# A change to a kernel

A Trainium2 kernel in Tile for eight cores. Each change is traced through the code before it is run; then its result is given, and at the end why.

## The inputs

From the reference program:

~~~python
kernel_name = 'mk_seq_preln_d1_jaxref_r4_1d669d'
~~~

The reference program's inputs, by name, type and shape, before any split over the cores:

~~~text
L0_attn_x: bfloat16 [8, 1024, 256]
L0_attn_ln_g: bfloat16 [256]
L0_attn_ln_b: bfloat16 [256]
L0_attn_W_in: bfloat16 [256, 1024]
L0_attn_conv_w: bfloat16 [512, 1, 4]
L0_attn_conv_b: bfloat16 [512]
L0_attn_W_xproj: bfloat16 [512, 96]
L0_attn_W_dt: bfloat16 [64, 512]
L0_attn_b_dt: bfloat16 [512]
L0_attn_A_log: bfloat16 [512, 16]
L0_attn_D_param: bfloat16 [512]
L0_attn_W_out: bfloat16 [512, 256]
L0_ffn_Wg: bfloat16 [256, 8]
L0_ffn_bg: bfloat16 [8]
L0_ffn_W1: bfloat16 [8, 256, 512]
L0_ffn_b1: bfloat16 [8, 512]
L0_ffn_W2: bfloat16 [8, 512, 256]
L0_ffn_b2: bfloat16 [8, 256]
L0_ffn_gamma: bfloat16 [256]
L0_ffn_beta: bfloat16 [256]
~~~

## The kernel

This version passes the check below. Parts that the changes do not touch are left out, as marked.

~~~python
import contextlib
from concourse import mybir
from concourse.masks import make_identity
F = mybir.ActivationFunctionType
A = mybir.AluOpType
BF = mybir.dt.bfloat16
F32 = mybir.dt.float32
ET = mybir.EngineType
TCS = [256, 256, 256, 128, 128]
NCH = len(TCS)
OFF = [sum(TCS[:i]) for i in range(NCH)]
NTS = [t // 128 for t in TCS]
# ... lines 13 to 19 stand in the diff
EPS = 1e-5
def input_shard_spec():
    return {"L0_attn_x": (("core_a", "core_b", "hbm"), None, None)}
def kernel(tc, ins, outs):
    nc = tc.nc
    V, S, P, T = nc.vector, nc.scalar, nc.gpsimd, nc.tensor
    out = outs[0]
    p = {k.replace("L0_", ""): v for k, v in ins.items()}
    x = p["attn_x"]
    events = []
    def at(t, f, *a):
        events.append((t, len(events), f, a))
    with contextlib.ExitStack() as es:
        cst = es.enter_context(tc.sbuf_pool(name="cst", bufs=1))
        sb = es.enter_context(tc.sbuf_pool(name="sb", bufs=2))
        ps = es.enter_context(tc.psum_pool(name="ps", bufs=1))
        def mm():
            return ps.tile([128, 512], F32, name="mm", tag="m", bufs=6)
# ... lines 38 to 42 left out
        cwr = sb.tile([1, 2048], BF, name="cwr", tag="dg", bufs=4)
# ... lines 44 to 50 left out
        for nm, ap, eng in (("g", p["attn_ln_g"], nc.sync), ("b", p["attn_ln_b"], nc.sync), ("cb", p["attn_conv_b"], nc.scalar), ("bdt", p["attn_b_dt"], nc.sync), ("D", p["attn_D_param"], nc.sync)):
            k = ap.shape[0] // 128
            eng.dma_start(out=rows[r0:r0 + k, :], in_=ap[:].rearrange("(k q) -> k q", q=128))
# ... lines 54 to 63 left out
        I = cst.tile([128, 128], BF, name="I")
# ... lines 65 to 71 left out
        cws = sb.tile([128, 4, 512], BF, name="cws", tag="Cb", bufs=4)
# ... lines 73 to 87 left out
        st = [dict() for _ in range(NCH)]
# ... lines 89 to 91 left out
        def consts0():
# ... lines 93 to 96 left out
            make_identity(nc, I[:])
        at(-5.0, consts0)
        def warm(n):
            pt = ps.tile([128, 512], F32, name="acc", tag="acc", bufs=1)
            for i in range(n):
                T.matmul(pt[:], lhsT=nk[:, 0:128], rhs=nk[:], start=True, stop=True)
        def vecs():
            pr = mm()
            T.matmul(pr[:, 0:16], lhsT=rows[:, :], rhs=I[:16, :16], start=True, stop=True)
            V.tensor_copy(vec[:], pr[:, 0:16])
        def cwp(k):
            pt = mm()
            T.matmul(pt[:], lhsT=ones[:], rhs=cwr[:].rearrange("o (c k) -> o k c", k=4)[:, k, :], start=True, stop=True)
            S.activation(cws[:, k, :], pt[:], F.Copy)
# ... lines 111 to 113 left out
        def late_loads(after):
            def ld(name, shape, src):
                t = cst.tile(shape, BF, name=name)
                i = nc.sync.dma_start(out=t[:], in_=src)
# ... lines 118 to 125 left out
            ld("bg", [1, 8], p["ffn_bg"][:].rearrange("(a d) -> a d", a=1))
            ld("W1", [128, 8, 2, 512], p["ffn_W1"][:, :, :].rearrange("e (k q) f -> q e k f", q=128))
            ld("W2", [128, 8, 4, 256], p["ffn_W2"][:, :, :].rearrange("e (k q) f -> q e k f", q=128))
        def lateconst():
            V.tensor_copy(I2[:], I[:].rearrange("q (t o) -> q t o", o=1).broadcast_to([128, 128, 2]))
            P.tensor_scalar(sel[:], I[0:32, 0:32], 1.0 / 256, None, A.mult)
            P.tensor_copy(sel1[:], I[0:8, 0:8].rearrange("q (e o) -> q e o", o=1).broadcast_to([8, 8, 128]))
            for k in range(4):
                P.tensor_scalar(dD[:, k, :], I[:], col("D", k), None, A.mult)
        def w1fold(lo, hi):
            if lo == 0:
                cell["fold"] = mm()
                T.matmul(cell["fold"][:, 0:32], lhsT=W["b1"][:, :], rhs=sel[:], start=True, stop=False, skip_group_check=True)
            for j in range(4 * lo, 4 * hi):
                for kt in range(2):
                    T.matmul(cell["fold"][:, j:j + 1], lhsT=W["W1"][:, j // 4, kt, j % 4 * 128:(j % 4 + 1) * 128], rhs=nk[:, 0:1], start=False, stop=j == 31 and kt == 1, skip_group_check=True)
# ... lines 142 to 149 stand in the diff
            S.activation(vt[:], cell["fold2"][:32, 0:128], F.Copy)
            cell["vd"] = nc.dram_tensor("vdram", [32, 128], BF)
            nc.sync.dma_start(out=cell["vd"][:, :], in_=vt[:])
        def w1fold4(e):
            nc.gpsimd.dma_start(out=W["W1"][:, e, :, :], in_=cell["vd"][4 * e:4 * e + 4, :].rearrange("(p o a) f -> p o (a f)", p=1, o=1).broadcast_to([128, 2, 512]), accum_op=A.add)
        def pstat(lo, hi):
            for b in range(lo, hi):
                V.bn_stats(bs[:, b, :], xt[:, b, :])
# ... lines 158 to 166 stand in the diff
            for b in range(lo, hi):
                i = V.tensor_scalar(h[:, b, :], xt[:, b, :], q[:, 0, b:b + 1], qk[:, 0, b:b + 1], A.mult, A.add)
            return i
        def pxr(lo, hi):
            V.tensor_scalar(qk[:, 1, lo:hi], q[:, 1, lo:hi], 1.0, None, A.add)
            V.scalar_tensor_tensor(qk[:, 2, lo:hi], mv[:, lo:hi, 0], -1.0, q[:, 1, lo:hi], A.mult, A.mult)
            for b in range(lo, hi):
                V.tensor_scalar(xr[:, b, :], xt[:, b, :], qk[:, 1, b:b + 1], qk[:, 2, b:b + 1], A.mult, A.add)
        def phT(c, cell):
            pt = mm()
            for k in range(2):
                for b in range(2):
                    T.matmul(pt[:, k * 256 + b * 128:k * 256 + (b + 1) * 128], lhsT=h[:, 2 * c + b, k * 128:(k + 1) * 128], rhs=I[:], start=True, stop=True)
            cell["hT", c] = pt
        def phT2(c, cell):
            for k in range(2):
                V.tensor_scalar(hT[:, k, 4 + c * 256:260 + c * 256], cell["hT", c][:, k * 256:(k + 1) * 256], col("g", k), col("b", k), A.mult, A.add)
        def pu(c, kp, cell):
            pt = mm()
            t0 = c * 256
            for kk in range(2):
                k = 2 * kp + kk
                i = 0
                for tap in range(4):
                    for kt in range(2):
                        T.matmul(pt[:, kk * 256:(kk + 1) * 256], lhsT=Wc[tap][:, kt, k * 128:(k + 1) * 128], rhs=hT[:, kt, 1 + tap + t0:257 + tap + t0], start=i == 0, stop=i == 7)
                        i += 1
            cell["u", c, kp] = pt
        def pu2(c, kp, cell, func):
            for kk in range(2):
                k = 2 * kp + kk
                S.activation(u[:, k, c * 256:(c + 1) * 256], cell["u", c, kp][:, kk * 256:(kk + 1) * 256], func, bias=col("cb", k))
        def pz(c, kp, cell):
            pt = mm()
            for kk in range(2):
                k = 2 * kp + kk
                for kt in range(2):
                    T.matmul(pt[:, kk * 256:(kk + 1) * 256], lhsT=Win[:, kt, 512 + k * 128:512 + (k + 1) * 128], rhs=hT[:, kt, 4 + c * 256:260 + c * 256], start=kt == 0, stop=kt == 1)
            cell["z", c, kp] = pt
        def pz2(c, kp, cell, func):
            S.activation(z[:, 2 * kp:2 * kp + 2, c * 256:(c + 1) * 256], cell["z", c, kp][:].rearrange("q (k t) -> q k t", k=2), func)
        def pdbc(c, cell):
            ts = slice(c * 256, (c + 1) * 256)
# ... lines 210 to 216 stand in the diff
            cell["dbc", c], cell["pB", c] = pt, pb
        def pdbc2(c, cell):
            ts = slice(c * 256, (c + 1) * 256)
            dbc = sb.tile([96, 256], BF, name="dbc")
            V.tensor_copy(dbc[:], cell["dbc", c][:96, :256])
            V.tensor_copy(Bt[:, 2 * c:2 * c + 2, :], cell["pB", c][:, :32].rearrange("q (b n) -> q b n", n=16))
            cell["dbcs", c] = dbc
            nc.sync.dma_start(out=cdram[:, ts], in_=dbc[80:96, :])
        def pdt(c, kp, cell):
            pt = mm()
            for kk in range(2):
                k = 2 * kp + kk
                T.matmul(pt[:, kk * 256:(kk + 1) * 256], lhsT=Wdt[:, k * 128:(k + 1) * 128], rhs=cell["dbcs", c][0:64, :], start=True, stop=True)
            cell["dt", c, kp] = pt
        def pdt2(c, kp, cell, func):
            for kk in range(2):
                k = 2 * kp + kk
                S.activation(dl[:, k, c * 256:(c + 1) * 256], cell["dt", c, kp][:, kk * 256:(kk + 1) * 256], func, bias=col("bdt", k))
        def aneg():
            S.activation(Aneg[:], Alog[:], F.Exp)
        def aneg2():
            V.tensor_scalar(Aneg[:], Aneg[:], -1.0, None, A.mult)
        def q0(c):
            d = st[c]
            o, n = OFF[c], TCS[c]
            d["du"] = sb.tile([128, 4, 256], BF, name="du", bufs=1)
            d["duT"] = sb.tile([128, 2, 512], BF, name="duT")
            V.tensor_tensor(d["du"][:, :, :n], dl[:, :, o:o + n], u[:, :, o:o + n], A.mult)
        def qT(c, b):
            d = st[c]
            pt = mm()
            for k in range(4):
                T.matmul(pt[:, k * 128:(k + 1) * 128], lhsT=d["du"][:, k, b * 128:(b + 1) * 128], rhs=I[:], start=True, stop=True)
            d["pT", b] = pt
        def qT2(c, b):
            if c == 0 and b == 0:
                V.tensor_copy(st[c]["duT"][:, b, :], st[c]["pT", b][:])
            else:
                S.activation(st[c]["duT"][:, b, :], st[c]["pT", b][:], F.Copy)
        def qg(c, b, lo=0, hi=8):
            if lo == 0:
                st[c].setdefault("dg", {})[b] = sb.tile([128, 8, 128, 2], BF, name="dg", tag="dg", bufs=4)
            V.tensor_tensor(
                st[c]["dg"][b][:, lo:hi], I2[:].rearrange("q t (o l) -> q o t l", o=1).broadcast_to([128, hi - lo, 128, 2]),
                Bt[:, OFF[c] // 128 + b, 2 * lo:2 * hi].rearrange("q (h o l) -> q h o l", o=1, l=2).broadcast_to([128, hi - lo, 128, 2]), A.mult)
        def qa0(c):
            a0 = sb.tile([128, 4, NST], F32, name="a0")
            V.tensor_tensor(a0[:], Aneg[:], dl[:, :, OFF[c]:OFF[c] + 1].broadcast_to([128, 4, NST]), A.mult)
            st[c]["a0"] = a0
        def qa1(c):
            S.activation(st[c]["a0"][:], st[c]["a0"][:], F.Exp)
        def qC(c):
            n = TCS[c]
            w = 2048 // n
            st[c]["Cb"] = []
            for j in range(16 // w):
                t = sb.tile([128, 2048], BF, name="Cb", tag="Cb", bufs=4)
                nc.sync.dma_start(out=t[:].rearrange("q (n t) -> q n t", t=n), in_=cdram[w * j:w * j + w, OFF[c]:OFF[c] + n].rearrange("(a n) t -> a n t", a=1).broadcast_to([128, w, n]))
                st[c]["Cb"].append(t)
        NR = 12
        def un(c, i):
            return i // UPK[c], SPU[c] * (i % UPK[c])
        def sbegin(c):
            d = st[c]
            d["carry"] = sb.tile([128, 4, NST], BF, name="carry")
            d["yz"] = sb.tile([128, 4, 256], BF, name="yz")
            if c == 0:
                pairs = [cst.tile([128, 1024], BF, name=f"rg{i}") for i in range(NR // 2)]
                W["ring"] = [pairs[i // 2][:, i % 2 * 512:i % 2 * 512 + 512] for i in range(NR)]
                for t in pairs:
                    V.memset(t[:].rearrange("q (n t) -> q n t", n=4)[:, :, 0:1], 0.0)
                fl = [xt[:].rearrange("q b d -> q (b d)")[:, i * 1024:(i + 1) * 1024] for i in range(2)]
                fl += [w[:].rearrange("q k c -> q (k c)") for w in Wc] + [Win[:, i, :] for i in range(2)] + [hT[:, i, 0:1024] for i in range(2)]
                W["a34"] = fl + [t[:] for t in pairs]
        def sexp(c, i):
            k, n0 = un(c, i)
            n = TCS[c]
            if c == 3:
                a = W["a34"][i]
                for j in range(4):
                    S.activation(a.rearrange("q (h s t) -> q h s t", h=2, t=128)[:, :, j, 1:], dl[:, k, OFF[c]:OFF[c] + 256].rearrange("q (h t) -> q h t", t=128)[:, :, 1:], F.Exp, scale=Aneg[:, k, n0 + j:n0 + j + 1])
                S.activation(a.rearrange("q (s t) -> q s t", t=128)[:, :, 0:1], zz[:].rearrange("q (n o) -> q n o", o=1), F.Copy)
                return
            a = W["ring"][(GU[c] + i) % NR].rearrange("q (n t) -> q n t", t=n)
            for j in range(SPU[c]):
                S.activation(a[:, j, 1:], dl[:, k, OFF[c] + 1:OFF[c] + n], F.Exp, scale=Aneg[:, k, n0 + j:n0 + j + 1])
        def scorr(c, k):
            st[c]["corr", k] = sb.tile([128, NST], BF, name="corr")
            P.tensor_tensor(st[c]["corr", k][:], st[c]["a0"][:, k, :], st[c - 1]["carry"][:, k, :], A.mult)
        def sm(c, i):
# ... lines 307 to 310 left out
            for j in range(SPU[c]):
                for b in range(NTS[c]):
                    n = n0 + j
                    ops.append((j * TCS[c] + b * 128, 128, d["duT"][:, b, k * 128:(k + 1) * 128], d["dg"][b][:, n // 2, :, n % 2]))
                if c > 0:
                    ops.append((j * TCS[c], 1, I[:], d["corr", k][:, n0 + j:n0 + j + 1]))
            for jj, (o, wd, lt, rh) in enumerate(ops):
                T.matmul(m[:, o:o + wd], lhsT=lt, rhs=rh, start=jj == 0, stop=jj == len(ops) - 1, skip_group_check=True)
            d["m", i] = m
        def sscan(c, i):
# ... lines 321 to 323 left out
            if c < 3:
                V.tensor_tensor_scan(d["s", i // 4][:, i % 4, :], W["ring"][(GU[c] + i) % NR], d["m", i][:], 0.0, A.mult, A.add)
            else:
                V.tensor_tensor_scan(d["s", i // 4][:, i % 4, :], W["a34"][i][:, (c - 3) * 512:(c - 2) * 512], d["m", i][:], 0.0, A.mult, A.add)
        def sr(c, i):
            d = st[c]
            k, n0 = un(c, i)
            n = TCS[c]
            r = sb.tile([128, 512], BF, name="r", bufs=6)
            eng = V if (i % 8 == 5 and c == 0) or (c == NCH - 1 and i in (11, 13, 15)) else P
            o = n0 * n % 2048
            eng.tensor_tensor(r[:], d["s", i // 4][:, i % 4, :], d["Cb"][n0 * n // 2048][:, o:o + 512], A.mult)
            d["r", i] = r
            if i % 4 == 3 and c + 1 < NCH:
                lo = SPU[c] * (i // 4 * 4 % UPK[c])
                P.tensor_copy(d["carry"][:, k, lo:lo + 4 * SPU[c]], d["s", i // 4][:].rearrange("q a (n t) -> q (a n) t", t=n)[:, :, n - 1])
        def sy(c, i):
            d = st[c]
            k, n0 = un(c, i)
            n, g = TCS[c], SPU[c]
            if i % 16 == 0:
                d["y"] = ps.tile([128, 512], F32, name="y", tag="y", bufs=1)
                for e in range(g):
                    T.matmul(d["y"][:, e * n:(e + 1) * n], lhsT=dD[:, k + e, :], rhs=u[:, k + e, OFF[c]:OFF[c] + n], start=e == 0, stop=False, skip_group_check=True)
            for j in range(g):
                T.matmul(d["y"][:, (k % g) * n:(k % g + 1) * n], lhsT=I[:], rhs=d["r", i][:, j * n:(j + 1) * n], start=False, stop=i % 16 == 15 and j == g - 1, skip_group_check=True)
        def syz(c, kp):
            d = st[c]
            n, g = TCS[c], SPU[c]
            V.tensor_tensor(d["yz"][:, g * kp:g * kp + g, :n], d["y"][:].rearrange("q (k t) -> q k t", k=g), z[:, g * kp:g * kp + g, OFF[c]:OFF[c] + n], A.mult)
        def ln_stats(c, src):
            d = st[c]
            NT, n = NTS[c], TCS[c]
            b_ = sb.tile([128, 2, 6], F32, name="bst2")
            m_ = sb.tile([128, 2, 2], F32, name="mv2")
            d["lq"] = sb.tile([128, 2, 2], F32, name="lq")
            d["lm"] = m_
            for b in range(NT):
                V.bn_stats(b_[:, b, :], src(b))
# ... lines 363 to 368 stand in the diff
            NT, n = NTS[c], TCS[c]
            V.scalar_tensor_tensor(d["lq"][:, 1, :NT], d["lm"][:, :NT, 0], -1.0, d["lq"][:, 0, :NT], A.mult, A.mult)
        def m1(c):
            d = st[c]
            NT, n = NTS[c], TCS[c]
            pt = mm()
            for b in range(NT):
                o = pt[:, b * 256:(b + 1) * 256]
                for k in range(4):
                    T.matmul(o, lhsT=d["yz"][:, k, b * 128:(b + 1) * 128], rhs=W["Wout"][:, k, :], start=k == 0, stop=False)
                T.matmul(o, lhsT=I[:], rhs=xr[:, OFF[c] // 128 + b, :], start=False, stop=True)
            d["p1"] = pt
        def m1b(c):
            d = st[c]
            NT, n = NTS[c], TCS[c]
            d["x2"] = sb.tile([128, 2, 256], F32, name="x2", bufs=1)
            S.activation(d["x2"][:].rearrange("q b d -> q (b d)")[:, :NT * 256], d["p1"][:, :NT * 256], F.Copy)
        def m2(c):
            d = st[c]
            NT, n = NTS[c], TCS[c]
            d["xf"] = sb.tile([128, 2, 256], BF, name="xf")
            d["x2b"] = sb.tile([128, 2, 256], BF, name="x2b")
            for b in range(NT):
                if c < NCH - 1:
# ... lines 393 to 398 stand in the diff
            NT, n = NTS[c], TCS[c]
            pt = mm()
            for k in range(2):
                for b in range(NT):
                    T.matmul(pt[:, k * n + b * 128:k * n + (b + 1) * 128], lhsT=d["xf"][:, b, k * 128:(k + 1) * 128], rhs=I[:], start=True, stop=True)
            d["p3"] = pt
        def m3b(c):
            d = st[c]
            NT, n = NTS[c], TCS[c]
            d["xfT"] = sb.tile([128, 2, 256], BF, name="xfT")[:, :, :n]
            d["xfp"] = sb.tile([128, 2, 256], BF, name="xfp")[:, :, :n]
            if c < NCH - 1:
                S.activation(d["xfT"], d["p3"][:, :2 * n].rearrange("q (k t) -> q k t", k=2), F.Copy)
            else:
                V.tensor_copy(d["xfT"], d["p3"][:, :2 * n].rearrange("q (k t) -> q k t", k=2))
            S.activation(d["xfp"], d["p3"][:, :2 * n].rearrange("q (k t) -> q k t", k=2), F.Copy, bias=1.0)
        def m4(c):
            d = st[c]
            NT, n = NTS[c], TCS[c]
            pt = mm()
            for b in range(NT):
                for k in range(2):
                    T.matmul(pt[:, b * 8:b * 8 + 8], lhsT=d["xfT"][:, k, b * 128:(b + 1) * 128], rhs=W["Wg"][:, k, :], start=k == 0, stop=False)
                T.matmul(pt[:, b * 8:b * 8 + 8], lhsT=ones[:], rhs=W["bg"][:], start=False, stop=True)
            d["p4"] = pt
        def m4b(c):
            d = st[c]
            NT, n = NTS[c], TCS[c]
            nt = NT
# ... lines 428 to 435 left out
        def m4e(c):
            d = st[c]
            S.activation(d["ex"], d["ex"], F.Exp)
        def m4c(c):
            d = st[c]
            NT, n = NTS[c], TCS[c]
            nt = NT
            w = sb.tile([128, 2, 8], F32, name="w")[:, :nt]
            sm_ = sb.tile([128, 2, 1], F32, name="sm")[:, :nt]
# ... lines 445 to 450 left out
        def m5(c):
            d = st[c]
            NT, n = NTS[c], TCS[c]
            pw = mm()
            for b in range(NT):
                T.matmul(pw[:8, b * 128:(b + 1) * 128], lhsT=d["wb"][:, b, :], rhs=I[:], start=True, stop=True)
            d["pw"] = pw
        def m5b(c):
            d = st[c]
            NT, n = NTS[c], TCS[c]
            d["wT"] = sb.tile([8, 256], BF, name="wT")[:, :n]
            V.tensor_copy(d["wT"], d["pw"][:8, :n])
            if not QUICK[c]:
                dr = nc.dram_tensor(f"wdram{c}", [8, n], BF)
                nc.sync.dma_start(out=dr[:, :], in_=d["wT"])
                d["wB"] = sb.tile([128, 8, 256], BF, name="wB", bufs=1)[:, :, :n]
                nc.sync.dma_start(out=d["wB"], in_=dr[:, :].rearrange("(o e) t -> o e t", o=1).broadcast_to([128, 8, n]))
        def m6(c):
            d = st[c]
            NT, n = NTS[c], TCS[c]
            tag = "acc" if c < NCH - 1 else "y"
            d["acc"] = ps.tile([128, 512], F32, name=tag, tag=tag, bufs=1)
            for b in range(NT):
                o = d["acc"][:, b * 256:(b + 1) * 256]
                T.matmul(o, lhsT=d["wT"][:, b * 128:(b + 1) * 128], rhs=W["b2"][:], start=b == 0, stop=False, skip_group_check=True)
                T.matmul(o, lhsT=I[:], rhs=d["xf"][:, b, :], start=False, stop=False, skip_group_check=True)
        def wsel(c, e):
            n, g = TCS[c], SPU[c]
            pt = mm()
            for j in range(g):
                T.matmul(pt[:, j * n:(j + 1) * n], lhsT=sel1[:, e + j, :], rhs=st[c]["wT"], start=True, stop=True)
                st[c]["ws", e + j] = pt[:, j * n:(j + 1) * n]
            st[c]["wp", e] = pt
        def wselb(c, e):
            n, g = TCS[c], SPU[c]
            if e == 0:
                st[c]["wB"] = sb.tile([128, 8, 256], BF, name="wB", bufs=1)[:, :, :n]
            S.activation(st[c]["wB"][:, e:e + g, :], st[c]["wp", e][:].rearrange("q (j t) -> q j t", t=n), F.Copy)
        def mxe(c, e):
            d = st[c]
            n = TCS[c]
            xe = sb.tile([128, 2, 256], BF, name="xe", bufs=3)
            src = d["ws", e] if c == NCH - 1 else d["wB"][:, e, :]
            V.tensor_tensor(xe[:, :, :n], d["xfp"], src.rearrange("q (a t) -> q a t", a=1).broadcast_to([128, 2, n]), A.mult)
            d["xe", e] = xe
        def mw1(c, e, fp):
            d = st[c]
            n, g = TCS[c], SPU[c]
            pt = mm() if c < NCH - 1 or e % 2 else ps.tile([128, 512], F32, name="m", tag="m", bufs=6)
            for ff in range(g):
                fi = g * fp + ff
                for kt in range(2):
                    T.matmul(pt[:, ff * n:(ff + 1) * n], lhsT=W["W1"][:, e, kt, fi * 128:(fi + 1) * 128], rhs=d["xe", e][:, kt, :n], start=kt == 0, stop=kt == 1)
            d["ph", e, fp] = pt
        def mrelu(c, e, fp):
            d = st[c]
            hh = sb.tile([128, 512], BF, name="hh", bufs=4)
            if (c == NCH - 1 and e % 2):
                V.tensor_scalar(hh[:], d["ph", e, fp][:], 0.0, None, A.max)
            else:
                S.activation(hh[:], d["ph", e, fp][:], F.Relu)
            d["hh", e, fp] = hh
        def mw2(c, e, fp):
            d = st[c]
            n, g = TCS[c], SPU[c]
            last = e == 7 and fp == 4 // g - 1
            for b in range(NTS[c]):
                for ff in range(g):
                    T.matmul(d["acc"][:, b * 256:(b + 1) * 256], lhsT=d["hh", e, fp][:, ff * n + b * 128:ff * n + (b + 1) * 128], rhs=W["W2"][:, e, g * fp + ff, :], start=False, stop=last and b == NTS[c] - 1 and ff == g - 1, skip_group_check=True)
        def m9(c):
            d = st[c]
            NT, n = NTS[c], TCS[c]
            o = sb.tile([128, 2, 256], BF, name="o")
            d["o"] = o
            for b in range(NT):
                if c < NCH - 1:
                    S.activation(o[:, b, :], d["acc"][:, b * 256:(b + 1) * 256], F.Identity, scale=d["lq"][:, 0, b:b + 1], bias=d["lq"][:, 1, b:b + 1])
                else:
                    V.tensor_scalar(o[:, b, :], d["acc"][:, b * 256:(b + 1) * 256], d["lq"][:, 0, b:b + 1], d["lq"][:, 1, b:b + 1], A.mult, A.add)
        def m10(c):
            d = st[c]
            NT, n = NTS[c], TCS[c]
            o = d["o"]
            E = P if c < NCH - 1 else V
            E.tensor_tensor(o[:, :NT], o[:, :NT], W["gam"][:].rearrange("q (o d) -> q o d", o=1).broadcast_to([128, NT, 256]), A.mult)
            E.tensor_tensor(o[:, :NT], o[:, :NT], d["x2b"][:, :NT], A.add)
        def gather(c):
            d = st[c]
            NT, n = NTS[c], TCS[c]
            ev = sb.tile([128, 4096], BF, name="ev", bufs=1)[:, :8 * NT * 256].rearrange("q (r f) -> q r f", r=8)
            with tc.collective(replica_groups=[list(range(8))], shared_outs=[ev], sems=1) as cc:
                (recv,) = cc.sems
                cc.remote_dma_broadcast_einops(ev, d["o"][:].rearrange("q b d -> q (b d)")[:, :NT * 256], remote_sem=recv, repeat="R p f -> S p R f")
                cc.wait_inc(recv, 16, acquire=[ev])
            for b in range(NT):
                for hf in range(2 if c == NCH - 1 else 1):
                    w = 8 if c < NCH - 1 else 4
                    (nc.scalar if hf else nc.sync).dma_start(
                        out=out[hf * w:hf * w + w, OFF[c] + b * 128:OFF[c] + (b + 1) * 128, :].rearrange("r q d -> q r d"), in_=ev[:, hf * w:hf * w + w, b * 256:(b + 1) * 256])
        cell = {}
        at(-4.9, warm, 8)
        for k in range(4):
            at(-4.8 + .01 * k, cwp, k)
        at(-4.7, aneg)
# ... lines 555 to 560 stand in the diff
        at(-4.25, warm, 7)
        at(-3.84, aneg2)
        for i in range(8):
            at(-4.2 + 0.01 * i + (.2 if i > 3 else 0), wcmul, i)
        at(-4.1, phT2, 0, cell)
        at(-3.85, lateconst)
        for kp in range(2):
            at(-3.8 + .2 * kp, pu, 0, kp, cell)
            at(-3.7 + .2 * kp, pu2, 0, kp, cell, F.Silu)
        at(-3.2, pdbc, 0, cell)
        at(-3.15, pdbc2, 0, cell)
        for kp in range(2):
            at(-3.1 + .1 * kp, pdt, 0, kp, cell)
            at(-3.05 + .1 * kp, pdt2, 0, kp, cell, F.Softplus)
        at(-2.9, qC, 0)
# ... lines 576 to 694 stand in the diff
~~~

## The check

Each version is built for the chip and then run in the instruction-level simulator with its race detector on. The run must end, and the outputs must be finite and agree with the reference within bounds. A version can fail by a data race, a semaphore race, a deadlock, NaN or inf, wrong values, a read of memory that it has not written, or a refusal by the build. The simulator fills memory that was never written with NaN and refuses most reads of bytes that still belong to an earlier tile. Tile gives a tile its slot at its first write; tiles of one tag take their slots in the order in which the code first writes them, while other ready work may be reordered; a deadlock over slots is found when the kernel is built. The race detector takes semaphore waits and drains, with what follows from them, as order. Queue order serves between TensorE's matmuls and transposes, except in the row-tile case below; on another engine it does not order a compute instruction's write after an earlier compute instruction's read, whatever the distance. It also counts as data races, when nothing orders them, two engines on one PSUM bank and 32-partition quadrant, reads included; two matmuls from different row tiles of one tiling mode into one bank and quadrant; and two Pool instructions in which different Q7 cores both read or both write the same 16 partitions, the cores being counted from each operand's start partition. A wait on an engine's compute instruction covers its earlier compute instructions. Most reads of SBUF or PSUM bytes last written under another tensor's name are refused, padding included.

## Change 1, to the kernel above

~~~diff
--- before.py
+++ after.py
@@ -13,7 +13,7 @@
 SPU = [512 // t for t in TCS]
 UPK = [16 // k for k in SPU]
 NUS = [4 * k for k in UPK]
-QUICK = [False, True, True, True, True]
+QUICK = [True] * 5
 GU = [sum(NUS[:i]) for i in range(NCH + 1)]
 NST = 16
 SEQ = 1024
@@ -142,8 +142,10 @@
         def w1fold2():
             v = cst.tile([128, 32], BF, name="fv")
             S.activation(v[:], cell["fold"][:, 0:32], F.Copy)
-            pt = mm()
-            T.matmul(pt[:32, 0:128], lhsT=v[:], rhs=I[:], start=True, stop=True)
+            cell["fv"] = v
+        def w1fold2b():
+            pt = mm()
+            T.matmul(pt[:32, 0:128], lhsT=cell["fv"][:], rhs=I[:], start=True, stop=True)
             cell["fold2"] = pt
         def w1fold3():
             vt = cst.tile([32, 128], BF, name="fvt")
@@ -158,9 +160,11 @@
             for b in range(lo, hi):
                 V.bn_aggr(mv[:, b, :], bs[:, b, :])
             V.tensor_scalar(q[:, 0, lo:hi], mv[:, lo:hi, 1], 1.0 + EPS, EPS * EPS, A.mult, A.add)
+        def ppow(lo, hi):
             P.tensor_tensor(q[:, 0, lo:hi], q[:, 0, lo:hi], mhalf[:, :hi - lo], A.pow)
         def pq1(lo, hi):
             V.tensor_scalar(q[:, 1, lo:hi], mv[:, lo:hi, 1], EPS, None, A.add)
+        def pq1p(lo, hi):
             P.tensor_tensor(q[:, 1, lo:hi], q[:, 1, lo:hi], mhalf[:, :hi - lo], A.pow)
         def ph(lo, hi):
             V.scalar_tensor_tensor(qk[:, 0, lo:hi], mv[:, lo:hi, 0], -1.0, q[:, 0, lo:hi], A.mult, A.mult)
@@ -210,7 +214,7 @@
             pt = mm()
             for k in range(4):
                 T.matmul(pt[:96, :256], lhsT=Wxp[:, k, :], rhs=u[:, k, ts], start=k == 0, stop=k == 3)
-            pb = mm()
+            pb = pt[:, 256:288]
             for b in range(2):
                 for k in range(4):
                     T.matmul(pb[:, b * 16:(b + 1) * 16], lhsT=u[:, k, c * 256 + b * 128:c * 256 + (b + 1) * 128], rhs=Wxp[:, k, 64:80], start=k == 0, stop=k == 3)
@@ -363,6 +367,9 @@
             for b in range(NT):
                 V.bn_aggr(m_[:, b, :], b_[:, b, :])
             V.tensor_scalar(d["lq"][:, 0, :NT], m_[:, :NT, 1], EPS, None, A.add)
+        def ln_pow(c):
+            d = st[c]
+            NT, n = NTS[c], TCS[c]
             P.tensor_tensor(d["lq"][:, 0, :NT], d["lq"][:, 0, :NT], mhalf[:, :NT], A.pow)
         def ln_nb(c):
             d = st[c]
@@ -393,6 +400,9 @@
                     S.activation(d["xf"][:, b, :], d["x2"][:, b, :], F.Identity, scale=d["lq"][:, 0, b:b + 1], bias=d["lq"][:, 1, b:b + 1])
                 else:
                     V.tensor_scalar(d["xf"][:, b, :], d["x2"][:, b, :], d["lq"][:, 0, b:b + 1], d["lq"][:, 1, b:b + 1], A.mult, A.add)
+        def m2b(c):
+            d = st[c]
+            NT, n = NTS[c], TCS[c]
             P.tensor_tensor(d["x2b"][:, :NT], d["x2"][:, :NT], W["bet"][:].rearrange("q (o d) -> q o d", o=1).broadcast_to([128, NT, 256]), A.add)
         def m3(c):
             d = st[c]
@@ -555,6 +565,7 @@
         at(-4.6, pstat, 0, 2)
         def phf():
             late_loads(ph(0, 2))
+        at(-4.55, ppow, 0, 2)
         at(-4.5, phf)
         at(-4.4, vecs)
         at(-4.3, phT, 0, cell)
@@ -576,119 +587,223 @@
         at(-2.8, qg, 0, 0, 0, 8)
         at(-2.8, qg, 0, 1, 0, 3)
         at(-2.7, q0, 0)
-        at(0.05, qg, 0, 1, 3, 8)
         for b in range(2):
             at(-2.2 + .02 * b, qT, 0, b)
             at(-2.15 + .02 * b, qT2, 0, b)
         at(-2.1, sbegin, 0)
+        tasks = {}
+        def key(f, a):
+            return (f.__name__,) + tuple(v for v in a if isinstance(v, int))
+        def task(pr, eng, dur, f, *a, deps=(), acq=(), rel=(), lat=0.0, fset=None, lock=None, k=None):
+            k = k or key(f, a)
+            assert k not in tasks, k
+            tasks[k] = dict(pr=pr, eng=eng, dur=dur, f=f, a=a, deps=[d for d in deps if d], acq=acq, rel=rel, lat=lat, fset=fset, lock=lock)
+        free = dict(m=6, mlead=4, s=3, r=6, y=1, acc=1, hh=4, xe=3, wB=1, x2=1, du=0, duT=1, dg=2, corr=2, Cb=2)
         U = 1.5
         TT = [U * GU[c] for c in range(NCH + 1)]
-        L = U * 32
+        GRP = [0, 1, 2, 3, 3]
+        def unit(g):
+            c = max(j for j in range(NCH) if GU[j] <= g)
+            return c, g - GU[c]
         for c in range(NCH):
-            T0 = TT[c]
-            if c > 0:
-                at(T0 - 16 * U, sbegin, c)
-                for k in range(4):
-                    at(T0 + U * (UPK[c] * k - 3.2), scorr, c, k)
-            for i in range(NUS[c]):
+            T0, g, n = TT[c], GRP[c], NUS[c]
+            for k in range(4):
+                if c > 0:
+                    last = UPK[c] * (k + 1) - 1
+                    pk = [("sr", c - 1, i) for i in range(UPK[c - 1] * k, UPK[c - 1] * (k + 1)) if i % 4 == 3]
+                    task(T0 + U * (UPK[c] * k - 4), "Pool", .15, scorr, c, k, deps=[("qa1", c)] + pk, acq=["corr"])
+            for i in range(n):
                 t = T0 + U * i
-                if c < 4:
-                    at(max(t - U * (NR - 1.6), -2.0) if c < 3 else T0 + U * (1.25 * i - 9), sexp, c, i)
-                at(max(t - U * 2.6, -1.9), sm, c, i)
-                at(t, sscan, c, i)
-                at(t + 0.3, sr, c, i)
-                lag = U * (3.2 if c < NCH - 1 else max(1.8, 3.3 - .15 * i))
-                at(t + lag + (1.7 if i == 16 else 0.21 if i == 17 else 0), sy, c, i)
+                k = i // UPK[c]
+                if c < 3:
+                    gu = GU[c] + i - NR
+                    task(max(t - U * 10, -2.0 + .01 * i), "ACT", .8, sexp, c, i, fset="exp", deps=[("pdt2", g, k // 2) if g else None, ("sscan",) + unit(gu) if gu >= 0 else None])
+                elif c == 3:
+                    dp = [("pxr", 7, 8)] if i < 2 else [("pz", 3, 1), ("pu", 3, 1)] if i < 10 else [("sscan", 2, 21 + 2 * (i - 10)), ("sscan", 2, 20 + 2 * (i - 10))]
+                    task(T0 + U * (1.2 * i - 10), "ACT", 1.7, sexp, c, i, fset="exp", deps=dp + [("pdt2", 3, 0), ("pdt2", 3, 1)])
+                task(t - U * 2.6, "PE", .36, sm, c, i, acq=["m", "mlead"], rel=["corr"] if c and i % UPK[c] == UPK[c] - 1 else (), deps=([("qT2", c, b) for b in range(NTS[c])] if c else []) + [("qg", c, b) + ((3, 8) if c == 0 and b else ()) for b in range(NTS[c]) if c or (b == 1 and i % 8 > 2)] + [("scorr", c, k) if c else None])
+                if i == n - 1:
+                    tasks["sm", c, i]["rel"] = list(tasks["sm", c, i]["rel"]) + ["duT"] + ["dg"]
+                task(t, "DVE", 1.12, sscan, c, i, deps=[("sexp", min(c, 3), i), ("sm", c, i)], acq=["s"] if i % 4 == 0 else (), rel=["m", "mlead"])
+                onv = (i % 8 == 5 and c == 0) or (c == NCH - 1 and i in (11, 13, 15))
+                task(t + 0.3, "DVE" if onv else "Pool", .35 if onv else 1.11 + (.3 if i % 4 == 3 else 0), sr, c, i, deps=[("sscan", c, i), ("qC", c) if c else None] + [("sr", c, j) for j in (i - 1, i - 2, i - 3) if i % 4 == 3], acq=["r"], rel=(["s"] if i % 4 == 3 else []) + (["Cb"] if i == n - 1 else []))
+                task(t + 3, "PE", .3 + (.35 if i % 16 == 0 else 0), sy, c, i, deps=[("sr", c, i), ("sy", c, i - 1) if i else None], acq=["y"] if i % 16 == 0 else (), rel=["r"])
                 if i % 16 == 15:
-                    at(t + lag + (2.4 if i == 15 and c < 3 else 1.4), syz, c, i // 16)
+                    task(t + 3.2, "DVE", .6, syz, c, i // 16, deps=[("sy", c, i), ("pz2", g, 0), ("pz2", g, 1)], rel=["y"])
         def timeP(c, t):
-            at(t, phT, c, cell)
-            at(t + 1.2, phT2, c, cell)
+            task(t, "PE", .35, phT, c, cell, deps=[("ph", 2 * c, 2 * c + 2)], acq=["m"])
+            task(t + 1.2, "DVE", .92, phT2, c, cell, deps=[("phT", c)], rel=["m"])
             for kp in range(2):
-                at(t + 2.6 + 2.4 * kp, pu, c, kp, cell)
-                at(t + 8.0 + .01 * kp, pu2, c, kp, cell, F.Silu)
-                at(t + 7.2 + 1.4 * kp, pz, c, kp, cell)
-                at(t + 8.8 + .2 * kp, pz2, c, kp, cell, F.Silu)
-            at(t + 12.3, pdbc, c, cell)
-            at(t + 14.5, pdbc2, c, cell)
+                task(t + 2.6 + 2.4 * kp, "PE", 2.3, pu, c, kp, cell, deps=[("phT2", c), ("phT2", c - 1) if c > 1 else None], acq=["m"])
+                task(t + 6.0 + .01 * kp, "ACT", .72, pu2, c, kp, cell, F.Silu, deps=[("pu", c, 0), ("pu", c, 1), ("pz", c, 0)], rel=["m"], fset="silu", lock=("silu", c))
+                task(t + 5.0 + 1.4 * kp, "PE", .57, pz, c, kp, cell, deps=[("phT2", c)], acq=["m"])
+                task(t + 6.2 + .2 * kp, "ACT", .5, pz2, c, kp, cell, F.Silu, deps=[("pz", c, kp)], rel=["m"], fset="silu", lock=("silu", c))
+            task(t + 7.3, "PE", .75, pdbc, c, cell, deps=[("pu2", c, 0), ("pu2", c, 1)], acq=["m"])
+            task(t + 7.5, "DVE", .45, pdbc2, c, cell, deps=[("pdbc", c)], rel=["m"])
             for kp in range(2):
-                at(t + 15.7 + .5 * kp, pdt, c, kp, cell)
-                at(t + 17.5 + .01 * kp, pdt2, c, kp, cell, F.Softplus)
-        def timeQ(c, tC):
-            at(tC, qC, c)
-            T0 = TT[c]
-            at(T0 - 12, q0, c)
+                task(t + 7.7 + .5 * kp, "PE", .32, pdt, c, kp, cell, deps=[("pdbc2", c)], acq=["m"])
+                task(t + 8.5 + .01 * kp, "ACT", .72, pdt2, c, kp, cell, F.Softplus, deps=[("pdt", c, 0), ("pdt", c, 1)], rel=["m"], fset="softplus", lock=("sp", c))
+        def timeQ(c):
+            g, T0 = GRP[c], TT[c]
+            task(T0 - 20, "SP", 0, qC, c, deps=[("pdbc2", g)], acq=["Cb"], lat=7.0)
+            task(T0 - 12, "DVE", .6 if NTS[c] == 2 else .34, q0, c, deps=[("pdt2", g, 0), ("pdt2", g, 1)], acq=["du", "duT"])
             for b in range(NTS[c]):
-                at(T0 - 10.5 + .3 * b, qT, c, b)
-                at(T0 - 9 + .3 * b, qT2, c, b)
-                at(T0 - 11 + 3.2 * b, qg, c, b)
-            at(T0 - 10.0, qa0, c)
-            at(T0 - 8.0, qa1, c)
-        def z0():
-            for kp in range(2):
-                pz2(0, kp, cell, F.Silu)
-        at(0.1, pstat, 2, 4)
-        at(1.6, ph, 2, 4)
-        timeP(1, 3.0)
+                task(T0 - 11.5, "PE", .3, qT, c, b, deps=[("q0", c)], acq=["m"], rel=["du"] if b == NTS[c] - 1 else ())
+                task(T0 - 11, "ACT", .48, qT2, c, b, deps=[("qT", c, b)], rel=["m"])
+                task(T0 - 11 + 3 * b, "DVE", 1.14, qg, c, b, deps=[("pdbc2", g)], acq=["dg"] if b == 0 else ())
+            task(T0 - 10.0, "DVE", .14, qa0, c, deps=[("pdt2", g, 0), ("pdt2", g, 1)])
+            task(T0 - 9.5, "ACT", .2, qa1, c, deps=[("qa0", c)], fset="exp")
+        task(0.0, "DVE", .8, qg, 0, 1, 3, 8)
         for kp in range(2):
-            at(3.0 + 8.7 + .2 * kp, pz, 0, kp, cell)
-            at(3.0 + 9.1 + .2 * kp, pz2, 0, kp, cell, F.Silu)
-        at(12.1, pstat, 4, 8)
-        at(14.0, ph, 4, 8)
+            task(9.0, "PE", .57, pz, 0, kp, cell, acq=["m"])
+            task(9.5, "ACT", .5, pz2, 0, kp, cell, F.Silu, deps=[("pz", 0, kp)], rel=["m"], fset="silu", lock=("silu", 1))
+        for j in range(1, 4):
+            t = (0.1, 0.1, 8, 20)[j]
+            task(t, "DVE", .95, pstat, 2 * j, 2 * j + 2)
+            task(t, "Pool", .68, ppow, 2 * j, 2 * j + 2, deps=[("pstat", 2 * j, 2 * j + 2)])
+            task(t + .1, "DVE", .6, ph, 2 * j, 2 * j + 2, deps=[("ppow", 2 * j, 2 * j + 2)])
+        timeP(1, 1.0)
         timeP(2, 24.0)
-        timeQ(1, 20.0)
-        timeQ(2, TT[1] + 10)
-        timeQ(3, TT[2] + 20)
-        timeQ(4, TT[3] + 2)
-        at(30.0, pq1, 0, 8)
+        timeP(3, 50.0)
+        for c in range(1, NCH):
+            timeQ(c)
+        task(25, "DVE", .08, pq1, 0, 8, deps=[("pstat", 6, 8)])
+        task(25, "Pool", .7, pq1p, 0, 8, deps=[("pq1", 0, 8)])
         for b in range(8):
-            at(33.0 + U * b, (lambda b=b: pxr(b, b + 1)))
-        timeP(3, L + 1.0)
-        at(36.0, w1fold, 0, 8)
-        at(38.5, w1fold2)
-        at(40.0, w1fold3)
+            task(28.0 + U * b, "DVE", .4, pxr, b, b + 1, deps=[("pq1p", 0, 8)])
+        for j in range(8):
+            task(24.0 + j, "PE", .5, w1fold, j, j + 1, acq=["m"] if j == 0 else (), deps=[("w1fold", j - 1, j) if j else ("at", 20)])
+        task(34, "ACT", .13, w1fold2, deps=[("w1fold", 7, 8)], rel=["m"])
+        task(34, "PE", .1, w1fold2b, deps=[("w1fold2",)], acq=["m"])
+        task(34, "ACT", .2, w1fold3, deps=[("w1fold2b",)], rel=["m"], lat=2.5)
         for e in range(8):
-            at(46.0 + 1.5 * e, w1fold4, e)
-        def timeM(c, t, dte, span):
+            task(42 + 3.0 * e, "Pool", 1.0, w1fold4, e, deps=[("w1fold3",)], lat=4.0)
+        def timeM(c):
             last = c == NCH - 1
-            at(t, m1, c)
-            if last:
-                at(t + .5, lambda: ln_stats(c, lambda b: st[c]["p1"][:, b * 256:(b + 1) * 256]))
-                hops = (.8, 1.8, 2.0, 2.5, 3.0, 3.4, 4.2, 4.5, 5.0, 5.5, 6.0, 6.5)
-            else:
-                at(t + 3.3, lambda: ln_stats(c, lambda b: st[c]["x2"][:, b, :]))
-                hops = (1.3, 6.3, 7.2, 8.8, 10.0, 11.5, 13.7, 14.6, 17.0, 18.0, 20.0, dte - 1.9)
-                if QUICK[c]:
-                    hops = tuple(.8 * v for v in hops[:-1]) + hops[-1:]
-            for dt, f in zip(hops, (m1b, ln_nb, m2, m3, m3b, m4, m4b, m4e, m4c, m5, m5b, m6)):
-                at(t + dt, f, c)
-            te = t + dte
-            x, y = (1.2, 1.7) if last else (2.0, 2.4)
-            nf = 4 // SPU[c]
+            t = TT[c + 1] + 3
+            NT = NTS[c]
+            two = NT == 2
+            task(t, "PE", .7 * NT, m1, c, deps=[("syz", c, j) for j in range(NUS[c] // 16)] + [("pxr", OFF[c] // 128 + b, OFF[c] // 128 + b + 1) for b in range(NT)], acq=["m"])
+            task(t, "ACT", .27 * NT, m1b, c, deps=[("m1", c), ("ln_stats", c) if last else None], rel=["m"], acq=["x2"])
+            src = "p1" if last else "x2"
+            def lnx():
+                ln_stats(c, lambda b: st[c]["p1"][:, b * 256:(b + 1) * 256] if last else st[c]["x2"][:, b, :])
+            task(t, "DVE", .45 * NT + .15, lnx, deps=[("m1", c) if last else ("m1b", c)], k=("ln_stats", c))
+            task(t, "Pool", .68, ln_pow, c, deps=[("ln_stats", c)])
+            task(t, "DVE", .1, ln_nb, c, deps=[("ln_pow", c)])
+            task(t, "DVE" if last else "ACT", .4 * NT, m2, c, deps=[("ln_nb", c), ("m1b", c)])
+            task(t, "Pool", .6 * NT, m2b, c, deps=[("m2", c)], rel=["x2"])
+            task(t, "PE", .16 * NT, m3, c, deps=[("m2", c)], acq=["m"])
+            task(t, "ACT", .5 * NT, m3b, c, deps=[("m3", c)], rel=["m"])
+            task(t, "PE", .15 * NT, m4, c, deps=[("m3b", c)], acq=["m"])
+            task(t, "DVE", .6, m4b, c, deps=[("m4", c)], rel=["m"])
+            task(t, "ACT", .11, m4e, c, deps=[("m4b", c)], fset="exp")
+            task(t, "DVE", .8, m4c, c, deps=[("m4e", c)])
+            task(t, "PE", .1 * NT, m5, c, deps=[("m4c", c)], acq=["m"])
+            task(t, "DVE", .2 + .08 * NT, m5b, c, deps=[("m5", c)], rel=["m"])
+            task(t + .2, "PE", .3 * NT, m6, c, deps=[("m5b", c)], acq=["y" if last else "acc"])
+            g = SPU[c]
+            span = (4.0, 4.0, 2.5, 1.2, 1.1)[c]
             for e in range(8):
-                s = te + span * e
-                if last and e % SPU[c] == 0:
-                    at(s - x - .2, wsel, c, e)
-                elif QUICK[c] and e % SPU[c] == 0:
-                    at(t + 17 + .35 * e, wsel, c, e)
-                    at(t + 18 + .35 * e, wselb, c, e)
-                at(s - x, mxe, c, e)
+                s_ = t + 10 + span * e
+                if e % g == 0:
+                    task(t + .1 * e, "PE", .3, wsel, c, e, deps=[("m5b", c)], acq=["m"] + (["wB"] if e == 0 and not last else []))
+                    if not last:
+                        task(t + .1 * e, "ACT", .48, wselb, c, e, deps=[("wsel", c, e)], rel=["m"])
+                task(s_ - 3, "DVE", .34, mxe, c, e, deps=[("wsel" if last else "wselb", c, e // g * g), ("m3b", c), ("mxe", c, e - 1) if e else None], acq=["xe"], rel=(["m"] if last and e % g == g - 1 else []) + (["wB"] if e == 7 and not last else []))
+                nf = 4 // g
                 for fp in range(nf):
-                    at(s + fp * span / nf, mw1, c, e, fp)
-                    at(s + fp * span / nf + .7, mrelu, c, e, fp)
-                    at(s + fp * span / nf + y, mw2, c, e, fp)
-            tf = te + 7 * span + (nf - 1) * span / nf + y + (.6 if last else 1.2)
-            at(tf, lambda: ln_stats(c, lambda b: st[c]["acc"][:, b * 256:(b + 1) * 256]))
-            at(tf + (.5 if last else 2.2), ln_nb, c)
-            at(tf + (.6 if last else 3.2), m9, c)
-            at(tf + (.7 if last else 5.0), m10, c)
-            print("MoE", c, round(t, 1), round(te, 1), round(tf, 1), [round(v, 1) for v in TT])
-            return tf + (1 if last else 7)
+                    pv = ("mw1", c, e, fp - 1) if fp else ("mw1", c, e - 1, nf - 1) if e else None
+                    task(s_, "PE", .6, mw1, c, e, fp, deps=[("mxe", c, e), ("w1fold4", e), pv], acq=["m"], rel=["xe"] if fp == nf - 1 else ())
+                    v = last and e % 2
+                    task(s_, "DVE" if v else "ACT", .6 if v else .48, mrelu, c, e, fp, deps=[("mw1", c, e, fp)], acq=["hh"], rel=["m"])
+                    pv = ("mw2", c, e, fp - 1) if fp else ("mw2", c, e - 1, nf - 1) if e else None
+                    task(s_, "PE", .57, mw2, c, e, fp, deps=[("mrelu", c, e, fp), ("m6", c), pv], rel=["hh"])
+            def lna():
+                ln_stats(c, lambda b: st[c]["acc"][:, b * 256:(b + 1) * 256])
+            def lnap():
+                ln_pow(c)
+            def lnan():
+                ln_nb(c)
+            t2 = t + 10
+            task(t2, "DVE", .45 * NT + .15, lna, deps=[("mw2", c, 7, 4 // g - 1), ("m2", c)], k=("lna", c))
+            task(t2, "Pool", .68, lnap, deps=[("lna", c)], k=("lnap", c))
+            task(t2, "DVE", .1, lnan, deps=[("lnap", c)], k=("lnan", c))
+            task(t2, "DVE" if last else "ACT", .45 * NT, m9, c, deps=[("lnan", c)], rel=["y" if last else "acc"])
+            task(t2, "DVE" if last else "Pool", .4 * NT if last else 1.15 * NT, m10, c, deps=[("m9", c), ("m2b", c)])
+            task(t2 + (0 if last else 6), "Pool", .1, gather, c, deps=[("m10", c), ("gather", c - 1) if c else None], lat=4.0)
         for c in range(NCH):
-            tM = TT[c + 1] - U + U * (3.2 if c < NCH - 1 else 1.8) + 1.4 + (.6 if c == NCH - 1 else 1.2)
-            te = timeM(c, tM, [30.0, 21.3, 21.3, 21.0, 8.0][c], [3.4, 3.1, 1.75, 0.9, 1.1][c])
-            at(te, gather, c)
+            timeM(c)
+        done = {("at", 20): 20.0}
+        avail = dict(ACT=0.0, DVE=2.2, PE=2.0, Pool=0.0, SP=0.0)
+        fset, lock = "exp", None
+        locks = {}
+        for k, v in tasks.items():
+            if v["lock"]:
+                locks.setdefault(v["lock"], set()).add(k)
+            for d in v["deps"]:
+                assert d in tasks or d in done, (k, d)
+        pools = {r: [0.0] * n for r, n in free.items()}
+        pools["du"] = [0.0]
+        left = set(tasks)
+        order = []
+        used = {}
+        while left:
+            best = None
+            for k in left:
+                v = tasks[k]
+                if v["eng"] == "ACT" and lock and v["lock"] != lock and (v["fset"] or v["lock"]):
+                    continue
+                ready = avail[v["eng"]]
+                ok = True
+                for d in v["deps"]:
+                    if d not in done:
+                        ok = False
+                        break
+                    ready = max(ready, done[d])
+                if not ok:
+                    continue
+                for r in v["acq"]:
+                    if not pools[r]:
+                        ok = False
+                        break
+                    ready = max(ready, min(pools[r]))
+                if not ok:
+                    continue
+                c_ = (ready, v["pr"])
+                if best is None or c_ < best[0]:
+                    best = (c_, k, ready)
+            assert best, sorted(left, key=lambda k: tasks[k]["pr"])[:20]
+            ready0 = best[2]
+            k = best[1]
+            v = tasks[k]
+            dur = v["dur"]
+            if v["eng"] == "ACT" and v["fset"] and v["fset"] != fset:
+                dur += 1.28
+                fset = v["fset"]
+            for r in v["acq"]:
+                pools[r].remove(min(pools[r]))
+            end = ready0 + dur
+            avail[v["eng"]] = end
+            done[k] = end + .22 + v["lat"]
+            for r in v["rel"]:
+                pools[r].append(end + .2)
+            if v["lock"]:
+                lock = v["lock"]
+                locks[lock].discard(k)
+                if not locks[lock]:
+                    lock = None
+            left.discard(k)
+            order.append((ready0, len(order), v["f"], v["a"], k))
+        print("MODEL", round(max(done.values()), 1), [round(done["sscan", c, 0], 1) for c in range(NCH)], round(done["sscan", 4, 15], 1))
         events.sort(key=lambda e: e[:2])
+        order.sort(key=lambda e: e[:2])
         with tc.manual_schedule(engines={ET.Activation, ET.DVE, ET.PE, ET.Pool}):
             for _, _, f, a in events:
                 f(*a)
+            for _, _, f, a, k in order:
+                if k[0] == "qa0" or k[:3] == ("sexp", 0, 0):
+                    pass
+                if k[0] == "qa0":
+                    sbegin(k[1])
+                f(*a)
~~~

### Trace

1. Hunks in order.
 - `QUICK = [True] * 5`: chunk 0 uses `wsel`/`wselb` instead of the `wdram0` bounce.
 - `w1fold2` is split; `fv` passes through `cell["fv"]`.
 - `pstat`/`pq1` lose their Pool power, which moves to `ppow`/`pq1p`.
 - `pb = pt[:, 256:288]`: one PSUM bank holds both `pdbc` results.
 - `ln_stats` and `m2` lose their Pool halves to `ln_pow` and `m2b`.
 - `ppow` is placed at -4.55.
 - The hand times after -2.1 become tasks, ordered by a greedy model with its own counts in `free`. The code order then fixes the queues of ACT, DVE, PE and Pool through `manual_schedule`.

2. `QUICK[0]`: does `wB` have a writer? `wselb(0, 0)` makes it, and e = 0, 2, 4, 6 each write `e:e + 2` (SPU[0] = 2). `mxe` depends on `("wselb", c, e // g * g)`. All eight rows are written before they are read.

3. Split functions. `w1fold2b` depends on `w1fold2`, and `w1fold3` on `w1fold2b`. `fv` has one writer and one reader. `ppow(0, 2)` at -4.55 falls between `pstat` at -4.6 and `phf` at -4.5. Groups 1 to 3 have `ppow` depending on `pstat`, and `ph` on `ppow`. `pxr` depends on `pq1p`. `ln_nb` follows `ln_pow`, both times. `m2b` depends on `m2` and precedes `m10`. No power step is lost.

4. The shared bank in `pdbc`. Columns 0:256 take 1 KiB, columns 256:288 another 128 bytes, inside 2 KiB. Could the `start` of `pb` wipe the first group? The first group has ended with `stop` at k = 3. The Trainium skill, on PSUM, says a first matmul clears the written bits of the bank and not its data. The groups are sequential, with b = 0 finished before b = 1 starts, so no later accumulation meets a cleared bit. `pdbc2` reads `cell["dbc", c][:96, :256]` and `cell["pB", c][:, :32]`, both fully written.

5. The names in the task list. `key` keeps only integers: `("pz", 0, 0)`, `("qg", 0, 1, 3, 8)`, `("sscan", 2, 31)` for `sexp(3, 15)` via 21 + 2·5. All exist. `("at", 20)` is seeded in `done`. The `assert` on dependencies holds for those checked.

6. PSUM accounting. `m=6`, `y=1`, `acc=1` match the tags and fill 8 banks. `wsel` of the last chunk holds a bank until `mxe` 3 and 7, which release it in the model too. `m1` of the last chunk is released by `m1b`, which depends on `ln_stats`. These agree.

7. How does the model choose? The choice is the least `(ready, v["pr"])`. The priority only breaks ties in `ready`; a far-future task is taken whenever the engine would otherwise stay idle. So only `deps` and `acq`, and on ACT the `lock`, keep a task back. A slot pool missing from `free`, or counted too high, lets the code order put a first write ahead of the instructions that must free its slot.

8. `duT`: the printed tile has the default of 2 buffers, chunk 0 took one in the events, and `duT=1` remains. Correct. `du` is likewise 1, once chunk 0's is done.

9. `dg`: `bufs=4`, two tiles per 256-token chunk. Chunk 0's two tiles are taken in the events (`qg` at -2.8), leaving one two-tile unit. The table says `dg=2`, and `acq=["dg"] if b == 0` takes one unit per chunk. Chunks 1 and 2 may therefore both be ordered before `sm(0, 31)` releases chunk 0: 6 tiles in 4 slots. `Cb=2` is too high in the same way: `bufs=4`, chunk 0 and chunk 1 use 2 tiles each.

10. `a0`: `a0 = sb.tile([128, 4, NST], F32, name="a0")` has 2 buffers, and `free` has no entry for it. `qa0(c)` depends only on `pdt2(GRP[c], ·)`. GRP is [0, 1, 2, 3, 3], so `qa0(3)` and `qa0(4)` become ready together after the chain of `timeP(3)`. That chain starts from `pstat(6, 8)`, which has no dependency on the scan.
 - The four tiles are for c = 1, 2, 3, 4. The third needs a0(1) free, after `scorr(1, 3)`, which needs the carry from `sr(0, 27)` and `sr(0, 31)`.
 - The fourth needs a0(2) free, after `scorr(2, 3)`, which needs `sr(1, 31)`, hence `sscan(1, 31)` on DVE.

11. Does DVE have idle moments in which these get taken? A `sscan` costs 1.12 against U = 1.5. `pz(0, 0)` and `pz(0, 1)` have no deps, so PE takes two `m` banks early; `pu(1, 0)`, `pu(1, 1)` and `pz(1, 0)` then hold three more until the Silu step. That leaves `sm` about one bank of six, so each scan waits for the next `sm` and DVE idles about 0.8 per step. The `silu` lock also stops all `sexp` until its whole set is done. In such a gap any ready DVE task goes in, whatever its priority.

12. Middle trip: `pdbc2(2)` is likely to finish during chunk 0 for this reason. `qg(2, 0)`, priority 85, then enters a gap before, say, `sscan(0, 25)`. DVE stops at `qg(2, 0)` for a `dg` slot held by chunk 0; that needs `sm(0, 31)` on PE; that needs an `m` bank freed by a `sscan` queued on DVE behind `qg(2, 0)`. That is a cycle.

13. Late trip: if DVE were packed throughout chunk 0, the same happens with `qa0(4)`. It costs 0.14 and is ready once `pdt2(3, ·)` is done; any gap before `sscan(1, 31)` suffices. DVE waits for a0(2), whose release waits for a later DVE scan. Exact model times were not computed; a fully packed DVE, served by priority (scan 31 of chunk 1 at 94.5, `qa0(4)` at 158), would avoid it.

14. Races: Tile supplies the semaphores for tile accesses, and the moved halves keep their operands. Pool touches no PSUM in `ppow`, `ln_pow`, `m2b`. No other fault shows.

15. Forecast: the slot cycle is probable through three separate undercounted or missing resources (`dg`, `Cb`, `a0`), any early filler on DVE closing it, and it would be found while the kernel is built. Values, bank sharing and ordering otherwise look sound, so a deadlock is the expected first failure.

Verdict before the run: it deadlocks (chance of passing: 20 in 100).

### Result

The version deadlocked.

~~~text
concourse.bass_interp.DeadlockException: Deadlock detected!
Tile Cb_1459 (needed by I-1460, InstDMACopy from kernel.py::278) is waiting for a slot of tag 'Cb' (without tag= or offset=, a tile's tag is its name) of pool 'sb' (bufs=4); all of that tag's slots are held by Cb_627, Cb_629, Cb_975, Cb_977.
Tile dg_1645 (needed by I-1646, InstTensorTensor from kernel.py::263) is waiting for a slot of tag 'dg' (without tag= or offset=, a tile's tag is its name) of pool 'sb' (bufs=4); all of that tag's slots are held by dg_1049, dg_1300, dg_1325, dg_987.
Tile y_1706 (needed by I-1707, InstMatmult from kernel.py::351) is waiting for a slot of tag 'y' (without tag= or offset=, a tile's tag is its name) of pool 'ps' (bufs=1); all of that tag's slots are held by y_1217.
If the tiles on a line above must be live at the same time, raise bufs= for their tag or give some of them another tag.
Core 0, ins I-1662, InstTensorTensor from kernel.py::357 deadlocked waiting for instruction I-1646, InstTensorTensor from kernel.py::263 to start in instruction I-1662
Core 0, ins I-1673, InstTensorTensor from kernel.py::504 deadlocked waiting for instruction I-1662, InstTensorTensor from kernel.py::357 to start in instruction I-1673
Core 0, ins I-1679, InstTensorTensor from kernel.py::268 deadlocked waiting for instruction I-1673, InstTensorTensor from kernel.py::504 to start in instruction I-1679
Core 0, ins I-1688, InstTensorTensor from kernel.py::268 deadlocked waiting for instruction I-1679, InstTensorTensor from kernel.py::268 to start in instruction I-1688
Core 0, ins I-1696, InstTensorTensor from kernel.py::504 deadlocked waiting for instruction I-1673, InstTensorTensor from kernel.py::504 to start in instruction I-1696
Core 0, ins I-1696, InstTensorTensor from kernel.py::504 deadlocked waiting for instruction I-1688, InstTensorTensor from kernel.py::268 to start in instruction I-1696
[cut]
~~~

## Trying a fix

Step 9 found it: `dg_1645` (line 263, `qg`) lacks a slot, holding DVE's `syz`, I-1662, so `y_1706` waits too; `Cb_1459` lacks one likewise. Two-tile chunks take one `dg` unit. Charge and return every tile, lower `Cb`, and count step 10's `a0`, the same slip.

~~~diff
--- before.py
+++ after.py
@@ -599,5 +599,5 @@
             assert k not in tasks, k
             tasks[k] = dict(pr=pr, eng=eng, dur=dur, f=f, a=a, deps=[d for d in deps if d], acq=acq, rel=rel, lat=lat, fset=fset, lock=lock)
-        free = dict(m=6, mlead=4, s=3, r=6, y=1, acc=1, hh=4, xe=3, wB=1, x2=1, du=0, duT=1, dg=2, corr=2, Cb=2)
+        free = dict(m=6, mlead=4, s=3, r=6, y=1, acc=1, hh=4, xe=3, wB=1, x2=1, du=0, duT=1, dg=2, corr=2, Cb=1, a0=2)
         U = 1.5
         TT = [U * GU[c] for c in range(NCH + 1)]
@@ -612,5 +612,5 @@
                     last = UPK[c] * (k + 1) - 1
                     pk = [("sr", c - 1, i) for i in range(UPK[c - 1] * k, UPK[c - 1] * (k + 1)) if i % 4 == 3]
-                    task(T0 + U * (UPK[c] * k - 4), "Pool", .15, scorr, c, k, deps=[("qa1", c)] + pk, acq=["corr"])
+                    task(T0 + U * (UPK[c] * k - 4), "Pool", .15, scorr, c, k, deps=[("qa1", c)] + pk, acq=["corr"], rel=["a0"] if k == 3 else ())
             for i in range(n):
                 t = T0 + U * i
@@ -624,5 +624,5 @@
                 task(t - U * 2.6, "PE", .36, sm, c, i, acq=["m", "mlead"], rel=["corr"] if c and i % UPK[c] == UPK[c] - 1 else (), deps=([("qT2", c, b) for b in range(NTS[c])] if c else []) + [("qg", c, b) + ((3, 8) if c == 0 and b else ()) for b in range(NTS[c]) if c or (b == 1 and i % 8 > 2)] + [("scorr", c, k) if c else None])
                 if i == n - 1:
-                    tasks["sm", c, i]["rel"] = list(tasks["sm", c, i]["rel"]) + ["duT"] + ["dg"]
+                    tasks["sm", c, i]["rel"] = list(tasks["sm", c, i]["rel"]) + ["duT"] + ["dg"] * NTS[c]
                 task(t, "DVE", 1.12, sscan, c, i, deps=[("sexp", min(c, 3), i), ("sm", c, i)], acq=["s"] if i % 4 == 0 else (), rel=["m", "mlead"])
                 onv = (i % 8 == 5 and c == 0) or (c == NCH - 1 and i in (11, 13, 15))
@@ -651,6 +651,6 @@
                 task(T0 - 11.5, "PE", .3, qT, c, b, deps=[("q0", c)], acq=["m"], rel=["du"] if b == NTS[c] - 1 else ())
                 task(T0 - 11, "ACT", .48, qT2, c, b, deps=[("qT", c, b)], rel=["m"])
-                task(T0 - 11 + 3 * b, "DVE", 1.14, qg, c, b, deps=[("pdbc2", g)], acq=["dg"] if b == 0 else ())
-            task(T0 - 10.0, "DVE", .14, qa0, c, deps=[("pdt2", g, 0), ("pdt2", g, 1)])
+                task(T0 - 11 + 3 * b, "DVE", 1.14, qg, c, b, deps=[("pdbc2", g)], acq=["dg"])
+            task(T0 - 10.0, "DVE", .14, qa0, c, deps=[("pdt2", g, 0), ("pdt2", g, 1)], acq=["a0"])
             task(T0 - 9.5, "ACT", .2, qa1, c, deps=[("qa0", c)], fset="exp")
         task(0.0, "DVE", .8, qg, 0, 1, 3, 8)
~~~

Two free `dg` units are now two tiles: chunk 1 takes both, and later chunks follow the last `sm` that returns them. `Cb` and `a0` follow their readers too. No tile is added, so space is unchanged. The changed greedy order could expose an uncounted tag such as `x2b` or `lq`, or an opener without a unit while its followers run, as with `s` or `wB`; these look roomy in the printed priorities, but the exact model times were not computed. Chance of passing: 72 in 100.

The patched version passed the check.

The run confirms that the slot cycle is gone. It cures the fault; the `Cb` and `a0` hunks are not proven alone. `Cb=1` counts chunks, so chunk 4's one-tile `qC` waits for `sr(2, 31)` although chunk 3 also needs only one of chunk 1's two slots. That is stricter than the pool needs. Another place to mend is `wsel`: for `e > 0` it depends on `m5b` alone, so nothing in the task list keeps it behind the `e == 0` call that takes the `wB` unit.

## Why change 1 failed

In a fixed queue order a first write may wait for its slot, but only if no use that must free the slot depends on what stands behind that write in its queue. With `dg` counted too high, the model placed a `qg` on DVE ahead of work that the freeing uses need. By the check's terms tiles of one tag are first written in code order, and a slot deadlock is found at build. Before the change the hand times of `timeQ` kept each chunk's first writes behind the uses that free its slots.

On a chip. The build stops while the instructions are being ordered, so no program exists and nothing reaches a chip.

The trace in hindsight. Step 9 decided it: `dg=2` and `Cb=2` beside chunk 0's tiles already taken. Step 12's instance is likely false: "`qg(2, 0)` for a `dg` slot held by chunk 0". The ids of the holders fit chunks 1 and 2 better, with chunk 3 waiting. By the code the cycle through `sm` then has the same shape, though the printed lines show it closing through `y`: `sy` on PE, I-1707, waits for the slot that `syz` on DVE, I-1662, must free from behind `qg`. Step 11's "idles about 0.8 per step" was a guess, never computed. Step 15 calls `dg` and `Cb` "undercounted"; the model counts both too high, as steps 7 and 9 have it.

Step 10's `a0` shortage is sound on the code but was not run alone: no printed line has an `a0` wait. The patched version accounts for it. The result settles that DVE does run ahead far enough to exhaust `dg`.

To carry over. When hand-set times are replaced by a greedy order with its own slot counts, compare each count with `bufs=`, the tiles taken per unit and the tiles already taken before the model starts. Look also for tags that have no count, and ask whether anything that must free a slot can be queued behind the write that waits for it.
